# A change to a kernel

A Trainium2 kernel in raw Bass. Each change is traced through the code before it is run; then its result is given, and at the end why.

## The inputs

The reference program's inputs, by name, type and shape:

~~~text
x: float32 [1250, 768]
src: int32 [20000]
dst: int32 [20000]
L0_gnn_W1: float32 [1024, 768]
L0_gnn_att_src1: float32 [8, 128]
L0_gnn_att_dst1: float32 [8, 128]
L0_gnn_b1: float32 [1024]
L0_gnn_W2: float32 [768, 1024]
L0_gnn_att_src2: float32 [1, 768]
L0_gnn_att_dst2: float32 [1, 768]
L0_gnn_b2: float32 [768]
L0_mix_ln1_g: float32 [768]
L0_mix_ln1_b: float32 [768]
L0_mix_qkv_w: float32 [768, 2304]
L0_mix_qkv_b: float32 [2304]
L0_mix_w_orf: float32 [12, 64, 384]
L0_mix_proj_w: float32 [768, 768]
L0_mix_proj_b: float32 [768]
L0_mix_ln2_g: float32 [768]
L0_mix_ln2_b: float32 [768]
L0_mix_fc1_w: float32 [768, 3072]
L0_mix_fc1_b: float32 [3072]
L0_mix_fc2_w: float32 [3072, 768]
L0_mix_fc2_b: float32 [768]
L0_ffn_P: float32 [8, 768, 16]
L0_ffn_C: float32 [8, 64, 16]
L0_ffn_W1: float32 [8, 64, 16, 32]
L0_ffn_b1: float32 [8, 64, 32]
L0_ffn_W2: float32 [8, 64, 32, 16]
L0_ffn_b2: float32 [8, 64, 16]
L0_ffn_G1: float32 [128, 256]
L0_ffn_g1b: float32 [256]
L0_ffn_G2: float32 [256, 768]
L0_ffn_g2b: float32 [768]
L1_gnn_W1: float32 [768, 768]
L1_gnn_a_src1: float32 [8, 96]
L1_gnn_a_dst1: float32 [8, 96]
L1_gnn_b1: float32 [768]
L1_gnn_W2: float32 [768, 768]
L1_gnn_a_src2: float32 [1, 768]
L1_gnn_a_dst2: float32 [1, 768]
L1_gnn_b2: float32 [768]
L1_mix_W_qkv: float32 [768, 2304]
L1_mix_W_proj: float32 [768, 768]
L1_mix_b_proj: float32 [768]
L1_mix_gamma: float32 [768]
L1_mix_beta: float32 [768]
L1_mix_random_features: float32 [256, 64]
L1_ffn_w_in: float32 [512, 768]
L1_ffn_g_in: float32 [768]
L1_ffn_w_out: float32 [768, 256]
L1_ffn_g_out: float32 [256]
~~~

## The kernel

This version passes the check below. Parts that the changes do not touch are left out, as marked.

~~~python
from contextlib import ExitStack, contextmanager
import numpy as np
import concourse.bass as bass
from concourse import mybir
F32 = mybir.dt.float32
BF16 = mybir.dt.bfloat16
F32R = mybir.dt.float32r
F16 = mybir.dt.float16
I32 = mybir.dt.int32
I16 = mybir.dt.int16
ACT = mybir.ActivationFunctionType
ALU = mybir.AluOpType
AX = mybir.AxisListType
N = 1250
E = 20000
D = 768
NT = 10
TP = N // NT
KB = D // 128
# ... lines 20 to 26 left out
WS = 5
OX = 3
OW = 3
EB = 4
NEG = -3.0e38
ES, ER, EM, EH = 8, 16, 64, 32
# ... lines 33 to 38 left out
    def __init__(self, nc, name):
        self.nc, self.name, self.sems = nc, name, []
# ... lines 41 to 43 left out
    def sb(self, name, shape, dt=F32):
        return self.ctx.enter_context(self.nc.sbuf_tensor(f"{self.name}_{name}", shape, dt))
    def ps(self, name, shape, dt=F32):
        return self.ctx.enter_context(self.nc.psum_tensor(f"{self.name}_{name}", shape, dt))
    def sem(self, name):
        s = self.nc.alloc_semaphore(f"{self.name}_{name}")
        self.sems.append(s)
        return s
# ... lines 52 to 57 left out
    def __init__(self, eng, sem, base=0):
        self.eng, self.sem, self.base, self.n = eng, sem, base, 0
    def done(self, ins):
        self.n += 1
        return ins.then_inc(self.sem, 1)
    def wait(self):
        self.eng.wait_ge(self.sem, self.base + self.n)
# ... lines 65 to 72 left out
def kblocks(ap2d):
    return ap2d.rearrange("(kb p) n -> p kb n", p=128)
def split_tile(dve, full, parts, t, split):
    cols = slice(t * TP, (t + 1) * TP)
# ... lines 77 to 79 left out
def edge_norm_stage(nc, ident, src, dst, lower, key_off, key_val, adj_d, eps, x_d, normed_d, gain_cols, shift_cols, yT):
    with Stage(nc, "edge") as S:
# ... lines 82 to 85 left out
        ones = S.sb("ones", [TP, TP])
# ... lines 87 to 102 left out
        stats, mv = S.sb("stats", [TP, NT, 2, 6]), S.sb("mv", [TP, NT, 2])
        std, rstd = S.sb("std", [TP, 2, NT]), S.sb("rstd", [TP, 2, NT])
        var2, epst = S.sb("var2", [TP, NT]), S.sb("epst", [TP, 1])
        tps = S.ps("tps", [128, 2, 512])
        x_ld, gains_ld, eps_set = [S.sem("x_ld0"), S.sem("x_ld1")], S.sem("gains_ld"), S.sem("eps_set")
        var_ready, var2_ready, std_ready, rstd_ready = (S.sem(s) for s in ("var_ready", "var2_ready", "std_ready", "rstd_ready"))
        normed, y_ready, turned, full_ready, high_done, low_done, stored = (S.sem(s) for s in (
            "normed", "y_ready", "turned", "full_ready", "high_done", "low_done", "stored"))
        norm_chain, std2_ready = S.sem("norm_chain"), S.sem("std2_ready")
# ... lines 112 to 119 left out
        def tile_at(i, first):
            at = [FIRST + 5 * (t // 2) + 11 + 2 * (t % 2) for t in range(NT)]
            return at.index(i - first) if i - first in at else None
# ... lines 123 to 125 left out
        FIRST = 3
        END = FIRST + 33 + 11
# ... lines 128 to 355 left out
def performer_stage(nc, name, y_parts, w_d, bias_cols, vbias_d, feat_d, per_head, m, scale, eps, out_d, edges=None, scan=None):
# ... lines 357 to 384 left out
        w_ld, w_high, w_split, o_st = S.sem("w_ld"), S.sem("w_high"), S.sem("w_split"), S.sem("o_st")
# ... lines 386 to 643 left out
def proj_stage(nc, name, ident, attn_d, w_d, bias_d, xn_d, x_d, sum_d, eps, gain, shift, yT, ahead=(), more_shift_d=None):
# ... lines 645 to 651 left out
        bias = S.sb("bias", [TP, D])
# ... lines 653 to 655 left out
        mv = S.sb("mv", [TP, NT, 2])
        std = S.sb("std", [TP, NT])
        rstd = S.sb("rstd", [TP, NT])
        epst = S.sb("epst", [TP, 1])
        full = S.sb("full", [128, 2, KB, TP]) if turn else None
        tps = S.ps("tps", [128, 2, 1024])
# ... lines 662 to 664 left out
        w_ld, bias_ld = S.sem("w_ld"), S.sem("bias_ld")
        rows_ld, chain = S.sem("rows_ld"), S.sem("chain")
        turned, kept, h_done, h_read, var_ready, std_ready = (S.sem(s) for s in (
            "turned", "kept", "h_done", "h_read", "var_ready", "std_ready"))
# ... lines 669 to 806 left out
        bias = S.sb("bias", [128, ob_n])
        ps = S.ps("ps", [128, 2, 1536])
        w_ld = [S.sem("w_ld0"), S.sem("w_ld1")]
        bias_ld, w_high, w_split, done, kept = (S.sem(s) for s in ("bias_ld", "w_high", "w_split", "done", "kept"))
# ... lines 811 to 890 left out
def dense_add_stage(nc, name, ident, xT, kb_n, w_d, bias_cols, sum_d, out_d, ahead=(), more_bias_d=None):
    ob_n = KB
    AS = 3
    with Stage(nc, name) as S:
        w = S.sb("w", [128, 2, kb_n, 128])
        bias = S.sb("bias", [128, ob_n])
# ... lines 897 to 899 left out
        ps = S.ps("ps", [128, 1536])
        tps = S.ps("tps", [128, 1536])
        w_ld = [S.sem("w_ld0"), S.sem("w_ld1")]
        acc_ld, stored = ([S.sem(f"{s}{u}") for u in range(AS)] for s in ("acc_ld", "stored"))
        bias_ld, done, kept, turned, summed = (S.sem(s) for s in ("bias_ld", "done", "kept", "turned", "summed"))
        ahead_ld, biased = S.sem("ahead_ld"), S.sem("biased")
        with nc.Block() as block:
# ... lines 907 to 955 left out
            def _(act):
                act.wait_ge(biased, 1)
                for g in range(ob_n):
                    for c, (c0, cn) in enumerate(CHUNKS):
# ... lines 960 to 962 left out
                        act.activation(y[:, g % 2, c0:c0 + cn], ps[:, c0:c0 + cn], ACT.Identity,
                                       bias=bias[:, g:g + 1]).then_inc(kept, 1)
# ... lines 965 to 977 left out
def mask_stage(nc, ident, adj_d, mask_d, counts_d):
    half = NT // 2
    with Stage(nc, "mask") as S:
# ... lines 981 to 983 left out
        tps = S.ps("tps", [128, 2, 2048])
# ... lines 985 to 987 left out
        with nc.Block() as block:
# ... lines 989 to 1017 left out
            def _(dve):
# ... lines 1019 to 1022 left out
                for s in range(NT):
                    if s + 1 < NT:
                        add(s + 1)
                    dve.wait_ge(turned, s + 1)
                    dve.tensor_scalar(mask[:, :, s * TP:(s + 1) * TP],
# ... lines 1028 to 1034 stand in the diff
    hh = max(heads // 2, 1)
    with Stage(nc, name) as S:
# ... lines 1037 to 1044 stand in the diff
        rows = S.sb("rows", [heads * NT, TP])
        tps = S.ps("tps", [128, 2, 1024])
# ... lines 1047 to 1051 left out
        w_ld, att_ld, bias_ld = [S.sem(f"w_ld{u}") for u in range(WS)], S.sem("att_ld"), S.sem("bias_ld")
        w_high, w_split, x_high = S.sem("w_high"), S.sem("w_split"), S.sem("x_high")
        x_ready, exp_ready, low_ready, chain = S.sem("x_ready"), S.sem("exp_ready"), S.sem("low_ready"), S.sem("chain")
# ... lines 1055 to 1060 stand in the diff
            @block.sync
            def _(sp):
                if not plain:
                    move_rows(sp, bias[:], row_bcast(bias_d, TP), bias_ld)
                for t in range(NT):
# ... lines 1066 to 1068 left out
                    if t == 1:
                        for kb in range(kb_n):
                            if kb >= WS:
                                sp.wait_ge(w_split, kb - WS + 1)
# ... lines 1073 to 1081 stand in the diff
                sp.dma_start(rows_d[0:heads * N].rearrange("(a n) -> a n", n=TP), rows[:]).then_inc(stored, 16)
                sp.wait_ge(stored, 16)
                if ahead:
# ... lines 1085 to 1090 stand in the diff
            @block.tensor
            def _(pe):
                def turn_tile(t):
# ... lines 1094 to 1098 left out
                        pe.wait_ge(kept, t - 1)
                    for kb in range(kb_n):
                        ins = pe.transpose(tps[:, t % 2, kb * 128:kb * 128 + TP], x[:, t % XS, kb * 128:(kb + 1) * 128],
                                           ident[0:TP, 0:TP])
                    ins.then_inc(turned, 1)
                turn_tile(0)
                for t in range(NT):
                    if t + 1 < NT:
# ... lines 1107 to 1110 left out
                    for c in range(2):
                        cols = slice(c * half, (c + 1) * half)
                        for kb in range(kb_n):
                            if t == 0 and c == 0:
                                pe.wait_ge(w_split, kb + 1)
                            for n, (xp, wp) in enumerate(((xT_hi, w_lo), (xT_lo, w_hi), (xT_hi, w_hi))):
                                ins = pe.matmul(hps[0:TP, t % 2, c * 512:c * 512 + half], xp[:, t % 2, kb, :],
# ... lines 1118 to 1123 stand in the diff
            @block.scalar
            def _(act):
# ... lines 1126 to 1132 left out
                def exp_low(t):
                    act.wait_ge(low_ready, t + 1)
                    act.activation(neg[:, t % 2, :], neg[:, t % 2, :], ACT.Exp).then_inc(exp_ready, 1)
                def high(t):
# ... lines 1137 to 1139 left out
                    act.copy(xT_hi[:, t % 2], turned_tile(t)).then_inc(x_high, 1)
# ... lines 1141 to 1144 left out
                for kb in range(kb_n):
                    act.wait_ge(w_ld[kb % WS], 16 * (kb // WS + 1))
# ... lines 1147 to 1159 left out
                act.copy(rows[:], tps[0:heads * NT, 0, 0:TP]).then_inc(rows_kept, 1)
            @block.vector
            def _(dve):
                steps_done = Chain(dve, chain)
                def terms(t):
# ... lines 1165 to 1170 left out
                    for r, to in enumerate((a_s, a_d)):
                        dve.tensor_reduce(to[:, :, t], prod[:, r, :].rearrange("p (h c) -> p h c", h=heads),
                                          AX.X, ALU.add).then_inc(reduced, 1)
                    dve.wait_ge(reduced, 2 * t + 2)
                def prepare(t):
# ... lines 1176 to 1181 left out
                    else:
                        dve.tensor_scalar(neg[:, t % 2, :], xt, 0.0, None, ALU.min).then_inc(low_ready, 1)
# ... lines 1184 to 1187 left out
                        steps_done.done(dve.tensor_scalar(neg[:, t % 2, :], neg[:, t % 2, :], -1.0, None, ALU.add))
                        steps_done.wait()
                        dve.tensor_tensor(xt, xt, neg[:, t % 2, :], ALU.add).then_inc(x_ready, 1)
                def low(t):
# ... lines 1192 to 1197 stand in the diff
                    prepare(1)
                low(0)
                for kb in range(kb_n):
                    dve.wait_ge(w_high, kb + 1)
                    dve.tensor_tensor(w_lo[:, kb, :], w[:, kb % WS, :], w_hi[:, kb, :].bitcast(F32),
                                      ALU.subtract).then_inc(w_split, 1)
                dve.wait_ge(att_ld, 64)
                for t in range(NT):
                    if not plain and t + 2 < NT:
                        prepare(t + 2)
                    if t:
# ... lines 1209 to 1223 stand in the diff
    def __init__(self, S, mask, rows_d, heads, mx, room=None, slots=2):
        self.rows_d, self.heads, self.mx, self.slots = rows_d, heads, mx, slots
        self.mask_d = None if len(mask.shape) == 3 else mask
        if room is not None:
            self.mask, self.row, self.sums = room
        else:
            self.mask = mask if self.mask_d is None else S.sb("mask", [TP, NT, N], BF16)
            self.row = S.sb("row", [TP, slots, N])
            self.sums = S.sb("sums", [TP, 2, N], BF16)
        self.top = S.sb("top", [TP, 2, NT])
        self.mask_ld, self.row_ld = S.sem("mask_ld"), [S.sem("row_ld0"), S.sem("row_ld1")]
        self.top_done, self.scanned, self.paced = S.sem("top_done"), S.sem("scanned"), S.sem("paced")
# ... lines 1236 to 1248 left out
    def tiles(self, dve, hd, u, d0, d1):
        for d in range(d0, d1):
            dve.tensor_tensor_reduce(self.sums[:, d % 2, :], self.mask[:, d, :], self.row[:, u, :], 1.0, NEG,
                                     ALU.add, ALU.max, self.top[:, u, d:d + 1]).then_inc(self.top_done, 1)
# ... lines 1253 to 1255 left out
    def finish(self, dve, hd, u):
        dve.tensor_copy(self.mx[:, bass.ds(hd, 1), :], self.top[:, u:u + 1, :]).then_inc(self.scanned, 1)
# ... lines 1258 to 1261 left out
def gat_shift_stage(nc, name, ident, heads, a_s, a_d, mx, a_s02, shift_d, scan=None):
    with Stage(nc, name) as S:
        m = S.sb("m", [TP, heads, NT])
        shift = S.sb("shift", [TP, 2, heads, NT])
        rows = S.sb("rows", [heads * NT, 2, TP])
        tps = S.ps("tps", [128, 2, 512])
# ... lines 1268 to 1303 left out
def gat_attend_stage(nc, name, adj, heads, width, h, a_s, a_s02, shift_d, out_d, h_d=None, base_d=None, bias_d=None):
# ... lines 1305 to 1476 left out
def one_head_project_stage(nc, name, ident, x_d, k, act_kind, bias_d, w_d, asrc_d, adst_d, mask_d, h_hi, h_lo, a_s08, a_s02, sh):
    kb_n = k // 128
    half = D // 2
    early = NT - 2
    with Stage(nc, name) as S:
# ... lines 1482 to 1484 left out
        neg = S.sb("neg", [TP, 2, k]) if act_kind == "elu" else None
        bias = S.sb("bias", [TP, k])
# ... lines 1487 to 1493 left out
        ones = S.sb("ones", [TP, TP])
        ends = S.sb("ends", [TP, 2])
        a_s, a_d = S.sb("a_s", [TP, NT]), S.sb("a_d", [TP, NT])
        top = S.sb("top", [TP, 2, NT])
        mx, m, low_shift = S.sb("mx", [TP, NT]), S.sb("m", [TP, NT]), S.sb("low_shift", [TP, NT])
        high_shift = S.sb("high_shift", [TP, NT])
        tps = S.ps("tps", [128, 2, 1024])
        hps = S.ps("hps", [128, 2, 1024])
        x_ld = [S.sem(f"x_ld{u}") for u in range(OX)]
        w_ld = [S.sem(f"w_ld{u}") for u in range(OW)]
        att_ld, bias_ld, mask_ld = S.sem("att_ld"), S.sem("bias_ld"), S.sem("mask_ld")
        w_high, w_split, x_high = S.sem("w_high"), S.sem("w_split"), S.sem("x_high")
# ... lines 1506 to 1520 left out
        with nc.Block() as block:
# ... lines 1522 to 1627 left out
            def _(dve):
# ... lines 1629 to 1701 left out
                dve.scalar_tensor_tensor(out=low_shift[:], in0=a_d[:], scalar=0.2, in1=m[:],
                                         op0=ALU.mult, op1=ALU.subtract).then_inc(shift_ready, 1)
                dve.tensor_tensor(high_shift[:], a_d[:], m[:], ALU.subtract).then_inc(shift_ready, 1)
# ... lines 1705 to 1709 left out
def one_head_attend_stage(nc, name, ident, counts_d, h_hi, h_lo, a_s08, a_s02, sh, base_d, x, mv, eps=None, xT=None, bit=None):
    groups = [(0, 3), (3, 3), (6, 3), (9, 1)]
    units = [(g, s) for g in range(len(groups)) for s in range(NT)]
    count = len(units)
    US, PR = 4, 6 if bit is not None else 8
# ... lines 1715 to 1717 left out
    with Stage(nc, name) as S:
# ... lines 1719 to 1724 left out
        if norm:
            xn = S.sb("xn", [TP, 4, D])
            std, rstd, epst = S.sb("std", [TP, NT]), S.sb("rstd", [TP, NT]), S.sb("epst", [TP, 1])
# ... lines 1728 to 1743 stand in the diff
            "u_done", "e_done", "p_done", "hi_done", "lo_done", "p_used"))
# ... lines 1745 to 1758 stand in the diff
            return s, slice(t0 * TP, (t0 + tn) * TP), tn * TP
        def wait_used(eng, i):
            g, s = units[i]
            if s == NT - 1:
                eng.wait_ge(o_done, sum(groups[g]))
            else:
                eng.wait_ge(p_used, g * (NT - 1) + s + 1)
        with nc.Block() as block:
            @block.sync
            def _(sp):
                for s in range(NT // 2):
                    rows = slice(2 * s, 2 * s + 2)
                    move_rows(sp, counts[:, rows, :], tokens(counts_d)[:, rows, :], counts_ld[s])
                for g, (t0, tn) in enumerate(groups):
# ... lines 1773 to 1782 stand in the diff
                    t, c = q // 2, q % 2
# ... lines 1784 to 1791 left out
                for i in range(count):
# ... lines 1793 to 1807 left out
                    if s < NT - 1:
# ... lines 1809 to 1820 stand in the diff
            @block.scalar
            def _(act):
                def keep(q):
                    t, c = q // 2, q % 2
                    act.wait_ge(turned, q + 1)
                    act.copy(xT[:, c * KB // 2:(c + 1) * KB // 2, t * TP:(t + 1) * TP],
                             tps[:, q % 2, 0:KB // 2 * 128].rearrange("p (kb n) -> p kb n", kb=KB // 2)[:, :, 0:TP]).then_inc(xT_kept, 1)
                def root(g):
                    t0, tn = groups[g]
                    act.wait_ge(var_ready, t0 + tn)
                    act.activation(std[:, t0:t0 + tn], mv[:, t0:t0 + tn, 1], ACT.Sqrt, bias=epst[:, 0:1]).then_inc(std_ready, 1)
# ... lines 1832 to 1856 stand in the diff
                        act.wait_ge(u_done, i + 1)
                        act.activation(e[:, i % US, 0:wd], e[:, i % US, 0:wd], ACT.Exp, bias=a_s02[:, s:s + 1]).then_inc(e_done, 1)
                    if 0 < i <= count:
# ... lines 1860 to 1862 left out
                        if j >= PR:
                            wait_used(act, j - PR)
                        act.copy(hi[:, j % PR, 0:wd], e[:, j % US, 0:wd]).then_inc(hi_done, 1)
                    if bit is not None:
# ... lines 1867 to 1881 stand in the diff
                        keep(i - 29)
# ... lines 1883 to 1891 left out
            def _(dve):
                steps_done = Chain(dve, chain)
                def evict(g):
# ... lines 1895 to 1907 left out
                    for t in range(t0, t0 + tn):
# ... lines 1909 to 1912 left out
                        dve.bn_aggr(mv[:, t, :], stats[:, t, :, :]).then_inc(var_ready, 1)
                def normalise(g):
                    t0, tn = groups[g]
                    dve.wait_ge(std_ready, g + 1)
                    steps_done.done(dve.reciprocal(rstd[:, t0:t0 + tn], std[:, t0:t0 + tn]))
                    steps_done.wait()
                    for t in range(t0, t0 + tn):
                        if t >= 4:
                            dve.wait_ge(turned, 2 * (t - 4) + 2)
# ... lines 1922 to 1988 stand in the diff
                        if i >= US:
# ... lines 1990 to 2000 left out
                    if 0 <= i - 2 < count:
                        j = i - 2
                        s, cols, wd = span(j)
                        dve.wait_ge(hi_done, j + 1)
# ... lines 2005 to 2028 stand in the diff
                        normalise(i // NT - 2)
# ... lines 2030 to 2033 left out
def router_stage(nc, ident, xT, p_d, c_d, w1_d, b1_d, z_parts_d, w1_parts_d, b1_parts_d, w_parts_d, wT, g2_cols, g2_d):
    sm = ES * EM
    with Stage(nc, "router") as S:
# ... lines 2037 to 2042 left out
        top = S.sb("top", [TP, 2, ES, 8])
# ... lines 2044 to 2060 left out
        with nc.Block() as block:
            @block.sync
            def _(sp):
                sp.dma_start(pw[:], kblocks(p_d)).then_inc(p_ld, 16)
# ... lines 2065 to 2338 left out
    groups = [(0, 4), (4, 3), (7, 3)]
# ... lines 2340 to 2346 left out
        xn = S.sb("xn", [TP, NT, D])
        stats, mv = S.sb("stats", [TP, NT, 2, 6]), S.sb("mv", [TP, NT, 2])
        std, rstd, epst = S.sb("std", [TP, NT]), S.sb("rstd", [TP, NT]), S.sb("epst", [TP, 1])
        gps = S.ps("gps", [128, 2, 512])
        ops = S.ps("ops", [128, 2, 1024])
        tps = S.ps("tps", [128, 2, 512])
        part_ld = [S.sem(f"part_ld{g}") for g in range(len(groups))]
        w_ld, b_ld, const_set = S.sem("w_ld"), S.sem("b_ld"), S.sem("const_set")
        combined, up_done, gel_done, down_done, x_ready = (S.sem(s) for s in (
            "combined", "up_done", "gel_done", "down_done", "x_ready"))
        var_ready, std_ready, normed, turned, high_done, kept = (S.sem(s) for s in (
            "var_ready", "std_ready", "normed", "turned", "high_done", "kept"))
# ... lines 2359 to 2517 left out
        ssq, std, rstd = S.sb("ssq", [TP, NT]), S.sb("std", [TP, NT]), S.sb("rstd", [TP, NT])
        epst, unround = S.sb("epst", [TP, 1]), S.sb("unround", [TP, 1])
        junk = S.sb("junk", [TP, 2, H])
        amax, ascale = S.sb("amax", [TP, NT]), S.sb("ascale", [TP, NT])
# ... lines 2522 to 2526 left out
        tps = S.ps("tps", [128, 2, 1024], BF16)
# ... lines 2528 to 2531 left out
        std_ready, v_ready, q_ready, out_ready, stored, back_ready = (S.sem(s) for s in (
            "std_ready", "v_ready", "q_ready", "out_ready", "stored", "back_ready"))
# ... lines 2534 to 2689 left out
def gat_one_head(nc, name, ident, x_d, k, act_kind, bias_d, w_d, asrc_d, adst_d, counts_d, mask_d, base_d, x_of, mv_of,
                 eps=None, xT_of=None, bit_of=None):
    with ExitStack() as ctx:
        h_hi, h_lo = (ctx.enter_context(nc.sbuf_tensor(f"{name}_{s}", [TP, NT, D + 2], F32R)) for s in ("h_hi", "h_lo"))
        sh = ctx.enter_context(nc.sbuf_tensor(f"{name}_sh", [TP, 2, N], F32))
        a_s08, a_s02 = (ctx.enter_context(nc.sbuf_tensor(f"{name}_{s}", [TP, NT], F32)) for s in ("a_s08", "a_s02"))
        one_head_project_stage(nc, f"{name}proj", ident, x_d, k, act_kind, bias_d, w_d, asrc_d, adst_d, mask_d,
                               h_hi, h_lo, a_s08, a_s02, sh)
        x, mv = x_of(), mv_of()
        xT = xT_of() if xT_of is not None else None
        bit = bit_of() if bit_of is not None else None
# ... lines 2701 to 2703 left out
def gps_two_layers(nc, inp, out_d):
    def dram(name, shape, dt=F32):
        return nc.dram_tensor(name, shape, dt).ap()
    xn_d, attn_d, sum_d, x2_d = (dram(s, [N, D]) for s in ("xn_d", "attn_d", "sum_d", "x2_d"))
    counts_d = dram("counts_d", [N, N], I16)
    h0_d, h1_d = dram("h0_d", [N, 8 * 129]), dram("h1_d", [N, 8 * 97])
# ... lines 2710 to 2713 left out
    rows_d, shift_d = dram("rows_d", [8 * N]), dram("shift_d", [2, 8 * N])
    z_parts_d = dram("z_parts_d", [3, 128, N], BF16)
    w1_parts_d = dram("w1_parts_d", [3, 128, EM * EH], BF16)
    b1_parts_d = dram("b1_parts_d", [3, ES, EM * EH], BF16)
# ... lines 2718 to 2723 stand in the diff
        return sb(ctx, f"{name}_hi", [128, KB, N], F32R), sb(ctx, f"{name}_lo", [128, KB, N], F32R)
# ... lines 2725 to 2730 stand in the diff
            key_val = sb(ctx, "key_val", [TP, EC])
            parts = high_low(ctx, "y0")
            edge_norm_stage(nc, ident, inp["src"], inp["dst"], inp["lower"], key_off, key_val, adj_flat, 1e-5,
                            inp["x"], xn_d, inp["L0_mix_ln1_g"], inp["L0_mix_ln1_b"], parts)
# ... lines 2735 to 2740 left out
        with ExitStack() as graph:
            with ExitStack() as mlp:
# ... lines 2743 to 2749 left out
                dense_add_stage(nc, "fc2", ident, hidden, 4 * KB, inp["L0_mix_fc2_w"], inp["L0_mix_fc2_b"], sum_d, sum_d,
                                ahead=[(counts[:], tokens(counts_d))], more_bias_d=inp["L0_gnn_b2"])
            gat_shift_stage(nc, "gat00shift", ident, 8, a_s, a_d, mx, a_s02, shift_d)
            gat_attend_stage(nc, "gat00att", counts, 8, 128, None, a_s, a_s02, shift_d, g1a_d, h_d=h0_d)
        with ExitStack() as layer:
            with ExitStack() as ffn:
                with ExitStack() as ctx:
# ... lines 2757 to 2762 left out
                    router_stage(nc, ident, xT, inp["L0_ffn_P"], inp["L0_ffn_C"], inp["L0_ffn_W1"], inp["L0_ffn_b1"],
                                 z_parts_d, w1_parts_d, b1_parts_d, w_parts_d, wT, inp["L0_ffn_g2b"], g2_d)
                    expert_stage(nc, z_parts_d, w1_parts_d, b1_parts_d, w_parts_d, inp["spread"], inp["L0_ffn_W2"],
                                 inp["L0_ffn_b2"], wT, comb_d, g2_d, x1)
                parts = high_low(layer, "y1")
# ... lines 2768 to 2774 stand in the diff
            counts = sb(graph, "counts1", [TP, NT, N], I16)
            proj_stage(nc, "proj1", ident, attn_d, inp["L1_mix_W_proj"], inp["L1_mix_b_proj"], xn_d, x2_d, sum_d,
                       1e-5, inp["L1_mix_gamma"], inp["L1_mix_beta"], None, ahead=[(counts[:], tokens(counts_d))], more_shift_d=inp["L1_gnn_b2"])
            gat_shift_stage(nc, "gat10shift", ident, 8, a_s, a_d, mx, a_s02, shift_d)
            gat_attend_stage(nc, "gat10att", counts, 8, 96, None, a_s, a_s02, shift_d, g1b_d, h_d=h1_d)
        with ExitStack() as ctx:
            x3, _, bit = gat_one_head(nc, "gat11", ident, g1b_d, D, "elu", inp["L1_gnn_b1"], inp["L1_gnn_W2"],
                                      inp["L1_gnn_a_src2"], inp["L1_gnn_a_dst2"], counts_d, mask_d, sum_d,
# ... lines 2783 to 2789 stand in the diff
def layout(inputs):
# ... lines 2791 to 2830 left out
~~~

## The check

Each version is built for the chip and then run in the instruction-level simulator with its race detector on. The run must end, and the outputs must be finite and agree with the reference within bounds. A version can fail by a data race, a semaphore race, a deadlock, NaN or inf, wrong values, a read of memory that it has not written, or a refusal by the build. The simulator fills memory that was never written with NaN and refuses most reads of bytes that still belong to an earlier tile. The race detector takes semaphore waits and drains, with what follows from them, as order. Queue order serves between TensorE's matmuls and transposes, except in the row-tile case below; on another engine it does not order a compute instruction's write after an earlier compute instruction's read, whatever the distance. It also counts as data races, when nothing orders them, two engines on one PSUM bank and 32-partition quadrant, reads included; two matmuls from different row tiles of one tiling mode into one bank and quadrant; and two Pool instructions in which different Q7 cores both read or both write the same 16 partitions, the cores being counted from each operand's start partition. A wait on an engine's compute instruction covers its earlier compute instructions. Most reads of SBUF or PSUM bytes last written under another tensor's name are refused, padding included.

## Change 1, to the kernel above

~~~diff
--- before.py
+++ after.py
@@ -1028,7 +1028,7 @@
                                       tps[0:TP, s % 2, 0:NT * 128].rearrange("p (d n) -> p d n", d=NT)[:, :, 0:TP],
                                       0.0, NEG, ALU.is_equal, ALU.mult).then_inc(kept, 1)
 def gat_project_stage(nc, name, ident, x_d, k, act_kind, bias_d, w_d, heads, width, asrc_d, adst_d, h, a_s, a_d, rows_d,
-                      ahead=(), h_d=None):
+                      ahead=(), h_d=None, ternary=None):
     kb_n = k // 128
     oc = heads * width
     half = oc // 2
@@ -1037,8 +1037,9 @@
         w = S.sb("w", [128, WS, oc])
         w_hi, w_lo = S.sb("w_hi", [128, kb_n, oc], F32R), S.sb("w_lo", [128, kb_n, oc], F32R)
         x = S.sb("x", [TP, XS, k])
-        neg = S.sb("neg", [TP, 2, k])
-        bias = S.sb("bias", [TP, k])
+        if act_kind is not None:
+            neg = S.sb("neg", [TP, 2, k])
+            bias = S.sb("bias", [TP, k])
         xT_hi, xT_lo = S.sb("xT_hi", [128, 2, kb_n, TP], F32R), S.sb("xT_lo", [128, 2, kb_n, TP], F32R)
         att = S.sb("att", [TP, 2, oc])
         prod = S.sb("prod", [TP, 2, oc])
@@ -1055,6 +1056,12 @@
         turned, kept, h_done, h_kept, reduced = (S.sem(s) for s in ("turned", "kept", "h_done", "h_kept", "reduced"))
         rows_turned, rows_kept, stored, ones_set = (S.sem(s) for s in ("rows_turned", "rows_kept", "stored", "ones_set"))
         plain = act_kind is None
+        if ternary is not None:
+            tw = [S.sb(f"tw{r}", [128, kn * cols]) for r, (_, kn, cols) in enumerate(ternary.weights)]
+            tq = [S.sb(f"tq{r}", [128, kn * cols], BF16) for r, (_, kn, cols) in enumerate(ternary.weights)]
+            tabs, tscale, tones = S.sb("tabs", [128, 2]), S.sb("tscale", [128, 2]), S.sb("tones", [128, 128])
+            tw_ld, tabs_done, tmean_done, tq_ready, tq_st, tones_set = (S.sem(s) for s in (
+                "tw_ld", "tabs_done", "tmean_done", "tq_ready", "tq_st", "tones_set"))
         def turned_tile(t):
             return tps[:, t % 2, 0:kb_n * 128].rearrange("p (kb n) -> p kb n", kb=kb_n)[:, :, 0:TP]
         with nc.Block() as block:
@@ -1073,9 +1080,16 @@
                             sp.dma_start(w[:, kb % WS, :], w_d[kb * 128:(kb + 1) * 128, :]).then_inc(w_ld[kb % WS], 16)
                         move_rows(sp, att[:, 0, :], row_bcast(asrc_d, TP), att_ld)
                         move_rows(sp, att[:, 1, :], row_bcast(adst_d, TP), att_ld)
+                        if ternary is not None:
+                            for r, (tw_d, kn, cols) in enumerate(ternary.weights):
+                                sp.dma_start(tw[r][:].rearrange("p (k n) -> p k n", k=kn), kblocks(tw_d)).then_inc(tw_ld, 16)
                 if h_d is not None:
                     sp.wait_ge(ones_set, 1)
                     for t in range(NT):
+                        if ternary is not None and t == 8:
+                            for r, (_, kn, cols) in enumerate(ternary.weights):
+                                sp.wait_ge(tq_ready, r + 1)
+                                sp.dma_start(ternary.rounded_d[r], tq[r][:]).then_inc(tq_st, 16)
                         sp.wait_ge(h_kept, t + 1)
                         move_rows(sp, h_d[t * TP:(t + 1) * TP, :], h[:, t].rearrange("p h w -> p (h w)"), h_st)
                 sp.wait_ge(rows_kept, 1)
@@ -1085,6 +1099,8 @@
                     sp.wait_ge(ahead_ld, 32 * len(ahead))
                 if h_d is not None:
                     sp.wait_ge(h_st, 32 * NT)
+                if ternary is not None:
+                    sp.wait_ge(tq_st, 32)
             @block.gpsimd
             def _(pool):
                 nc.gpsimd.memset(h[:, :, :, width:width + 1], 1.0).then_inc(ones_set, 1)
@@ -1118,6 +1134,11 @@
                                                 wp[:, kb, cols], start=(kb == 0 and n == 0),
                                                 stop=(kb == kb_n - 1 and n == 2))
                     ins.then_inc(h_done, 1)
+                    if ternary is not None and t == 4:
+                        pe.wait_ge(tones_set, 1)
+                        for r in range(2):
+                            pe.wait_ge(tabs_done, r + 1)
+                            pe.matmul(tps[:, 0, 1022 + r:1023 + r], tones[:], tabs[:, r:r + 1], start=True, stop=True).then_inc(tmean_done, 1)
                 pe.wait_ge(reduced, NT * 2)
                 pe.transpose(tps[0:heads * NT, 0, 0:TP], a_s[:].rearrange("p h t -> p (h t)"),
                              ident[0:TP, 0:TP]).then_inc(rows_turned, 1)
@@ -1192,6 +1213,26 @@
                     dve.wait_ge(x_high, t + 1)
                     dve.tensor_tensor(xT_lo[:, t % 2], turned_tile(t), xT_hi[:, t % 2].bitcast(F32),
                                       ALU.subtract).then_inc(kept, 1)
+                def ternary_sums():
+                    for r in range(2):
+                        dve.wait_ge(tw_ld, 32)
+                        dve.tensor_reduce(tabs[:, r:r + 1], tw[r][:], AX.X, ALU.add, apply_absolute_value=True).then_inc(tabs_done, 1)
+                def ternary_scales():
+                    dve.wait_ge(tmean_done, 2)
+                    for r, (_, kn, cols) in enumerate(ternary.weights):
+                        steps_done.done(dve.tensor_scalar(ternary.wmean[:, r:r + 1], tps[:, 0, 1022 + r:1023 + r],
+                                                          1.0 / (kn * 128 * cols), 1e-5, ALU.mult, ALU.max))
+                    steps_done.wait()
+                    steps_done.done(dve.reciprocal(tscale[:], ternary.wmean[:]))
+                    steps_done.wait()
+                def ternary_round(r):
+                    steps_done.done(dve.tensor_scalar(tw[r][:], tw[r][:], tscale[:, r:r + 1], ROUND, ALU.mult, ALU.add))
+                    steps_done.wait()
+                    steps_done.done(dve.tensor_scalar(tw[r][:], tw[r][:], ROUND, 1.0, ALU.subtract, ALU.min))
+                    steps_done.wait()
+                    dve.tensor_scalar(tq[r][:], tw[r][:], -1.0, None, ALU.max).then_inc(tq_ready, 1)
+                if ternary is not None:
+                    dve.memset(tones[:], 1.0).then_inc(tones_set, 1)
                 if not plain:
                     dve.wait_ge(bias_ld, 32)
                     prepare(0)
@@ -1209,15 +1250,24 @@
                         low(t)
                     if t >= 2:
                         terms(t - 2)
+                    if ternary is not None and t == 4:
+                        ternary_sums()
+                    if ternary is not None and t == 6:
+                        ternary_scales()
+                    if ternary is not None and t in (6, 7):
+                        ternary_round(t - 6)
                 terms(NT - 2)
                 terms(NT - 1)
 ROUND = 1.5 * 2.0 ** 23
+class Ternary:
+    def __init__(self, win_d, wout_d, rounded_d, wmean):
+        self.weights = ((win_d, KB, 2 * wout_d.shape[0]), (wout_d, wout_d.shape[0] // 128, D))
+        self.rounded_d, self.wmean = rounded_d, wmean
 class BitRows:
-    def __init__(self, sb, win_d, wout_d, gin_d):
-        self.weights = ((win_d, KB, 2 * wout_d.shape[0]), (wout_d, wout_d.shape[0] // 128, D))
+    def __init__(self, sb, ternary, gin_d):
+        self.weights, self.wmean, self.rounded_d = ternary.weights, ternary.wmean, ternary.rounded_d
         self.gin_d = gin_d
         self.quantised = [sb(f"w{k}q", [128, kb_n, cols], BF16) for k, (_, kb_n, cols) in enumerate(self.weights)]
-        self.wmean = sb("wmean", [128, 2])
         self.q = sb("q", [TP, NT, D], BF16)
         self.amax = sb("amax", [TP, NT])
 class MaxScan:
@@ -1728,16 +1778,11 @@
             tps = S.ps("tps", [128, 2, 512])
         if bit is not None:
             xn, gin = S.sb("xn", [TP, 3, D]), S.sb("gin", [TP, D])
-            w = S.sb("w", [128, KB * bit.weights[0][2]])
-            std, rstd, epst = S.sb("std", [TP, 2, NT]), S.sb("rstd", [TP, 2, NT]), S.sb("epst", [TP, 2])
-            var2, both_rstd, shift = S.sb("var2", [TP, NT]), S.sb("both_rstd", [TP, NT]), S.sb("shift", [TP, NT])
-            ascale, unround, ones = S.sb("ascale", [TP, NT]), S.sb("unround", [TP, 1]), S.sb("ones", [128, 128])
-            wabs, wscale = S.sb("wabs", [128, 2]), S.sb("wscale", [128, 2])
-            mps = S.ps("mps", [128, 2])
-            w_ld, gin_ld, wsum_done, wmean_done, w_ready = (S.sem(s) for s in (
-                "w_ld", "gin_ld", "wsum_done", "wmean_done", "w_ready"))
-            var2_ready, std2_ready, scale_ready, v_ready, q_ready = (S.sem(s) for s in (
-                "var2_ready", "std2_ready", "scale_ready", "v_ready", "q_ready"))
+            std, rstd, epst = S.sb("std", [TP, NT]), S.sb("rstd", [TP, NT]), S.sb("epst", [TP, 1])
+            shift, ascale = S.sb("shift", [TP, NT]), S.sb("ascale", [TP, NT])
+            rounding, unround = S.sb("rounding", [TP, 1]), S.sb("unround", [TP, 1])
+            w_ld, gin_ld, scale_ready, top_ready, rounded, v_ready, q_ready = (S.sem(s) for s in (
+                "w_ld", "gin_ld", "scale_ready", "top_ready", "rounded", "v_ready", "q_ready"))
         counts_ld = [S.sem(f"counts_ld{s}") for s in range(NT // 2)]
         x_ld = [S.sem(f"x_ld{g}") for g in range(len(groups))]
         u_done, e_done, p_done, hi_done, lo_done, p_used = (S.sem(s) for s in (
@@ -1745,14 +1790,14 @@
         o_done, o_read, var_ready, std_ready, chain = (S.sem(s) for s in ("o_done", "o_read", "var_ready", "std_ready", "chain"))
         normed, turned, xT_kept, eps_set = (S.sem(s) for s in ("normed", "turned", "xT_kept", "eps_set"))
         def group_at(i, first):
-            g = (i - first - NT - PR) // NT
-            return g if (i - first - NT - PR) % NT == 0 and 0 <= g < len(groups) else None
+            g = (i - first - NT - 3) // NT
+            return g if (i - first - NT - 3) % NT == 0 and 0 <= g < len(groups) else None
         def tile_at(i, first):
             for g, (t0, tn) in enumerate(groups):
-                if 0 <= i - first - (g + 1) * NT - PR < tn:
-                    return t0 + i - first - (g + 1) * NT - PR
+                if 0 <= i - first - (g + 1) * NT - 3 < tn:
+                    return t0 + i - first - (g + 1) * NT - 3
             return None
-        END = 5 * NT + PR + 11
+        END = 5 * NT + 17
         def span(i):
             g, s = units[i]
             t0, tn = groups[g]
@@ -1773,10 +1818,9 @@
                     move_rows(sp, x[:, t0:t0 + tn, :], tokens(base_d)[:, t0:t0 + tn, :], x_ld[g])
                 if bit is not None:
                     move_rows(sp, gin[:], row_bcast(bit.gin_d, TP), gin_ld)
-                    for r, (w_d, kb_n, cols) in enumerate(bit.weights):
-                        if r:
-                            sp.wait_ge(w_ready, r)
-                        sp.dma_start(w[:, 0:kb_n * cols].rearrange("p (k n) -> p k n", k=kb_n), kblocks(w_d)).then_inc(w_ld, 16)
+                    for r in range(2):
+                        sp.dma_start(bit.quantised[r].rearrange("p k n -> p (k n)"), bit.rounded_d[r]).then_inc(w_ld, 16)
+                    sp.wait_ge(w_ld, 32)
             @block.tensor
             def _(pe):
                 def turn(q):
@@ -1809,12 +1853,6 @@
                         ins.then_inc(p_used, 1)
                     if norm and i >= 2 * NT and i % NT < 6:
                         turn((i // NT - 2) * 6 + i % NT)
-                    if bit is not None and i in (8, 18):
-                        r = i // NT
-                        if r == 0:
-                            pe.wait_ge(eps_set, 4)
-                        pe.wait_ge(wsum_done, r + 1)
-                        pe.matmul(mps[:, r:r + 1], ones[:], wabs[:, r:r + 1], start=True, stop=True).then_inc(wmean_done, 1)
                 if norm:
                     for q in range(12, 2 * NT):
                         turn(q)
@@ -1832,25 +1870,26 @@
                 def bit_root(g):
                     t0, tn = groups[g]
                     act.wait_ge(var_ready, t0 + tn)
-                    act.activation(std[:, 0, t0:t0 + tn], mv[:, t0:t0 + tn, 1], ACT.Sqrt, bias=epst[:, 0:1]).then_inc(std_ready, 1)
-                def bit_root2(g):
-                    t0, tn = groups[g]
-                    act.wait_ge(var2_ready, g + 1)
-                    act.activation(std[:, 1, t0:t0 + tn], var2[:, t0:t0 + tn], ACT.Sqrt, bias=epst[:, 1:2]).then_inc(std2_ready, 1)
+                    act.activation(std[:, t0:t0 + tn], mv[:, t0:t0 + tn, 1], ACT.Sqrt, bias=epst[:, 0:1],
+                                   scale=1.0 + 1e-6).then_inc(std_ready, 1)
                 def bit_norm(t):
                     g = t // 3
                     act.wait_ge(scale_ready, g + 1)
                     if t >= 3:
                         act.wait_ge(q_ready, t - 2)
-                    act.activation(xn[:, t % 3, :], x[:, t, :], ACT.Identity, scale=both_rstd[:, t:t + 1],
+                    act.activation(xn[:, t % 3, :], x[:, t, :], ACT.Identity, scale=rstd[:, t:t + 1],
                                    bias=shift[:, t:t + 1]).then_inc(normed, 1)
                 def bit_round(t):
+                    act.wait_ge(top_ready, t // 3 + 1)
+                    act.activation(xn[:, t % 3, :], xn[:, t % 3, :], ACT.Identity, scale=ascale[:, t:t + 1],
+                                   bias=rounding[:, 0:1]).then_inc(rounded, 1)
+                def bit_integers(t):
                     act.wait_ge(v_ready, t + 1)
                     act.activation(bit.q[:, t, :], xn[:, t % 3, :], ACT.Identity, bias=unround[:, 0:1]).then_inc(q_ready, 1)
                 if norm:
                     act.wait_ge(eps_set, 1)
                 if bit is not None:
-                    act.wait_ge(eps_set, 4)
+                    act.wait_ge(eps_set, 3)
                 for i in range(END if bit is not None else count + 1):
                     if i < count:
                         s, cols, wd = span(i)
@@ -1867,15 +1906,15 @@
                         g = group_at(i, 2)
                         if g is not None:
                             bit_root(g)
-                        g = group_at(i, 4)
-                        if g is not None:
-                            bit_root2(g)
-                        t = tile_at(i, 6)
+                        t = tile_at(i, 4)
                         if t is not None:
                             bit_norm(t)
                         t = tile_at(i, 8)
                         if t is not None:
                             bit_round(t)
+                        t = tile_at(i, 10)
+                        if t is not None:
+                            bit_integers(t)
                     if norm and i in (20, 30, 40):
                         root(i // NT - 2)
                     if norm and 29 <= i < 35:
@@ -1922,67 +1961,37 @@
                         dve.wait_ge(var_ready, t + 1)
                         dve.tensor_scalar(xn[:, t % 4, :], x[:, t, :], mv[:, t, 0:1], rstd[:, t:t + 1],
                                           ALU.subtract, ALU.mult).then_inc(normed, 1)
-                def weight_sum(r):
-                    _, kb_n, cols = bit.weights[r]
-                    dve.wait_ge(w_ld, 16 * (r + 1))
-                    dve.tensor_reduce(wabs[:, r:r + 1], w[:, 0:kb_n * cols], AX.X, ALU.add, apply_absolute_value=True).then_inc(wsum_done, 1)
-                def weight_step(r, k):
-                    _, kb_n, cols = bit.weights[r]
-                    wt = w[:, 0:kb_n * cols]
-                    if k == 0:
-                        dve.wait_ge(wmean_done, r + 1)
-                        steps_done.done(dve.tensor_scalar(bit.wmean[:, r:r + 1], mps[:, r:r + 1], 1.0 / (kb_n * 128 * cols), 1e-5,
-                                                          ALU.mult, ALU.max))
-                        steps_done.wait()
-                        steps_done.done(dve.reciprocal(wscale[:, r:r + 1], bit.wmean[:, r:r + 1]))
-                        steps_done.wait()
-                        steps_done.done(dve.tensor_scalar(wt, wt, wscale[:, r:r + 1], ROUND, ALU.mult, ALU.add))
-                    elif k == 1:
-                        steps_done.wait()
-                        steps_done.done(dve.tensor_scalar(wt, wt, ROUND, 1.0, ALU.subtract, ALU.min))
-                    else:
-                        steps_done.wait()
-                        dve.tensor_scalar(bit.quantised[r].rearrange("p k n -> p (k n)"), wt, -1.0, None, ALU.max).then_inc(w_ready, 1)
-                def bit_var(g):
+                def bit_scale(g):
                     tiles = slice(groups[g][0], sum(groups[g]))
                     dve.wait_ge(std_ready, g + 1)
-                    steps_done.done(dve.reciprocal(rstd[:, 0, tiles], std[:, 0, tiles]))
-                    steps_done.wait()
-                    steps_done.done(dve.tensor_tensor(var2[:, tiles], rstd[:, 0, tiles], rstd[:, 0, tiles], ALU.mult))
-                    steps_done.wait()
-                    dve.tensor_tensor(var2[:, tiles], var2[:, tiles], mv[:, tiles, 1], ALU.mult).then_inc(var2_ready, 1)
-                def bit_scale(g):
-                    tiles = slice(groups[g][0], sum(groups[g]))
-                    dve.wait_ge(std2_ready, g + 1)
-                    steps_done.done(dve.reciprocal(rstd[:, 1, tiles], std[:, 1, tiles]))
-                    steps_done.wait()
-                    steps_done.done(dve.tensor_tensor(both_rstd[:, tiles], rstd[:, 0, tiles], rstd[:, 1, tiles], ALU.mult))
-                    steps_done.wait()
-                    dve.scalar_tensor_tensor(out=shift[:, tiles], in0=mv[:, tiles, 0], scalar=-1.0, in1=both_rstd[:, tiles],
+                    steps_done.done(dve.reciprocal(rstd[:, tiles], std[:, tiles]))
+                    steps_done.wait()
+                    dve.scalar_tensor_tensor(out=shift[:, tiles], in0=mv[:, tiles, 0], scalar=-1.0, in1=rstd[:, tiles],
                                              op0=ALU.mult, op1=ALU.mult).then_inc(scale_ready, 1)
-                def bit_rows(t):
+                def bit_largest(t):
                     v = xn[:, t % 3, :]
                     dve.wait_ge(normed, t + 1)
                     steps_done.done(dve.tensor_tensor(v, v, gin[:], ALU.mult))
                     steps_done.wait()
                     steps_done.done(dve.tensor_reduce(bit.amax[:, t:t + 1], v, AX.X, ALU.max, apply_absolute_value=True))
-                    steps_done.wait()
-                    steps_done.done(dve.tensor_scalar(bit.amax[:, t:t + 1], bit.amax[:, t:t + 1], 1e-5, None, ALU.max))
-                    steps_done.wait()
-                    steps_done.done(dve.reciprocal(ascale[:, t:t + 1], bit.amax[:, t:t + 1]))
-                    steps_done.wait()
-                    steps_done.done(dve.tensor_scalar(ascale[:, t:t + 1], ascale[:, t:t + 1], 127.0, None, ALU.mult))
-                    steps_done.wait()
-                    steps_done.done(dve.tensor_scalar(v, v, ascale[:, t:t + 1], ROUND, ALU.mult, ALU.add))
-                    steps_done.wait()
+                def bit_tops(g):
+                    tiles = slice(groups[g][0], sum(groups[g]))
+                    steps_done.wait()
+                    steps_done.done(dve.tensor_scalar(bit.amax[:, tiles], bit.amax[:, tiles], 1e-5, None, ALU.max))
+                    steps_done.wait()
+                    steps_done.done(dve.reciprocal(ascale[:, tiles], bit.amax[:, tiles]))
+                    steps_done.wait()
+                    dve.tensor_scalar(ascale[:, tiles], ascale[:, tiles], 127.0, None, ALU.mult).then_inc(top_ready, 1)
+                def bit_clip(t):
+                    v = xn[:, t % 3, :]
+                    dve.wait_ge(rounded, t + 1)
                     dve.tensor_scalar(v, v, ROUND + 127.0, ROUND - 128.0, ALU.min, ALU.max).then_inc(v_ready, 1)
                 if norm:
                     dve.memset(epst[:], eps).then_inc(eps_set, 1)
                 if bit is not None:
-                    dve.memset(epst[:, 0:1], 1e-5).then_inc(eps_set, 1)
-                    dve.memset(epst[:, 1:2], 1e-6).then_inc(eps_set, 1)
+                    dve.memset(epst[:], 1e-5 * 1e-6).then_inc(eps_set, 1)
+                    dve.memset(rounding[:], ROUND).then_inc(eps_set, 1)
                     dve.memset(unround[:], -ROUND).then_inc(eps_set, 1)
-                    dve.memset(ones[:], 1.0).then_inc(eps_set, 1)
                 for i in range(END if bit is not None else count + 2):
                     if i < count:
                         s, cols, wd = span(i)
@@ -2005,24 +2014,22 @@
                         dve.tensor_tensor(lo[:, j % PR, 0:wd], e[:, j % US, 0:wd], hi[:, j % PR, 0:wd].bitcast(F32),
                                           ALU.subtract).then_inc(lo_done, 1)
                     if bit is not None:
-                        if i in (10, 21):
-                            weight_sum(i // NT - 1)
-                        if i in (13, 14, 15, 24, 25, 26):
-                            weight_step(i // NT - 1, (i - 13) % 11)
                         g = group_at(i, 0)
                         if g is not None:
                             evict(g)
                         g = group_at(i, 3)
                         if g is not None:
-                            bit_var(g)
-                        g = group_at(i, 5)
-                        if g is not None:
                             bit_scale(g)
-                        t = tile_at(i, 7)
+                        t = tile_at(i, 5)
                         if t is not None:
                             if t == 0:
                                 dve.wait_ge(gin_ld, 32)
-                            bit_rows(t)
+                            bit_largest(t)
+                            if t + 1 == sum(groups[t // 3]):
+                                bit_tops(t // 3)
+                        t = tile_at(i, 9)
+                        if t is not None:
+                            bit_clip(t)
                     if norm and i in (18, 28, 38):
                         evict(i // NT - 1)
                     if norm and i in (22, 32):
@@ -2718,6 +2725,7 @@
     w_parts_d = dram("w_parts_d", [ES, 2 * EM, N], F16)
     comb_d = dram("comb_d", [EG, ES * ER, N])
     g2_d = dram("g2_d", [D])
+    rounded_d = [dram(f"rounded{r}_d", [128, cols], BF16) for r, cols in enumerate((KB * 512, 2 * D))]
     def sb(ctx, name, shape, dt=F32, side="left"):
         return ctx.enter_context(nc.sbuf_tensor(name, shape, dt, side=side))
     def high_low(ctx, name):
@@ -2725,6 +2733,7 @@
     with ExitStack() as top:
         ident = sb(top, "ident", [128, 128])
         a_s, a_d, a_s02, mx = (sb(top, s, [TP, 8, NT]) for s in ("a_s", "a_d", "a_s02", "mx"))
+        ternary = Ternary(inp["L1_ffn_w_in"], inp["L1_ffn_w_out"], rounded_d, sb(top, "wmean", [128, 2]))
         load_rows_stage(nc, "ident", inp["ident"], ident[:])
         with ExitStack() as ctx:
             key_off = sb(ctx, "key_off", [TP, EC], I32)
@@ -2768,7 +2777,7 @@
                 mix_stage(nc, ident, comb_d, inp["L0_ffn_G1"], inp["L0_ffn_g1b"], inp["L0_ffn_G2"], x1, 1e-5,
                           x2_d, xn_d, parts)
             gat_project_stage(nc, "gat10proj", ident, xn_d, D, None, None, inp["L1_gnn_W1"], 8, 96,
-                              inp["L1_gnn_a_src1"], inp["L1_gnn_a_dst1"], None, a_s, a_d, rows_d, h_d=h1_d)
+                              inp["L1_gnn_a_src1"], inp["L1_gnn_a_dst1"], None, a_s, a_d, rows_d, h_d=h1_d, ternary=ternary)
             performer_stage(nc, "perf1", parts, inp["L1_mix_W_qkv"], None, None, inp["L1_mix_random_features"], False, 256,
                             1.0, 1e-6, attn_d, scan=(mask_d, rows_d, 8, mx))
         with ExitStack() as graph:
@@ -2783,7 +2792,7 @@
                                       lambda: sb(ctx, "x3", [TP, NT, D], side="right"),
                                       lambda: sb(ctx, "mv3", [TP, NT, 2], side="right"),
                                       bit_of=lambda: BitRows(lambda s, shape, dt=F32: sb(ctx, f"bitrows_{s}", shape, dt, side="right"),
-                                                             inp["L1_ffn_w_in"], inp["L1_ffn_w_out"], inp["L1_ffn_g_in"]))
+                                                             ternary, inp["L1_ffn_g_in"]))
             bitlinear_stage(nc, ident, x3, bit, inp["L1_ffn_g_out"], out_d)
 def columns(a):
     return a.reshape(-1, 128).T
~~~

### Trace

1. Hunks in order.
- `gat_project_stage` gains `ternary`; `neg` and `bias` exist only when `act_kind` is set.
- New `tw0/1`, `tq0/1`, `tabs`, `tscale`, `tones` and six semaphores.
- SP loads `tw`, stores `tq` at `t == 8`, and waits `tq_st` 32.
- PE at `t == 4` issues two matmuls into `tps[:, 0, 1022 + r]`.
- DVE gets `ternary_sums` (t=4), `ternary_scales` (t=6) and `ternary_round` (t=6, 7).
- `Ternary` and `BitRows` share `wmean` and `rounded_d`.
- The attend stage loses its weight work, `mps` and the second root. The offset PR becomes 3, `END` becomes 67, and the row quantising is split between DVE and ACT.
- The top level adds `rounded{r}_d` and `wmean`, and passes `ternary` to `gat10proj` and to `BitRows`.

2. Are `neg` and `bias` touched in the plain call? The bias load sits under `if not plain`, and so do `prepare(0)`, `prepare(1)` and `prepare(t + 2)`. No printed plain path names them.

3. Space in `gat10proj`, per partition.
- w 15360, w_hi and w_lo 36864, xT pair 12000, att and prod 12288, h 31040, y1 parts 60000. These sum to 167552.
- rows, ident, a_s, a_d, a_s02 and mx add about 2300.
- tw is 12288 + 6144, tq is 6144 + 3072, and the small ones about 530, so 28178.
- The total is about 198030 plus `XS` times 3072. Three slots give about 207250 and four about 210320, against about 208 KiB. `XS` is in a left-out line, so this is close but not shown to overflow.

4. Can the weight loads block? In SP's `t == 1` branch they follow w and att with no new wait. `tw_ld` receives 16 twice, and `dve.wait_ge(tw_ld, 32)` takes only the full sum, so both transfers have landed. SP's store waits `tq_ready` 1 and 2, which come from DVE trips 6 and 7. SP sits there only after all x loads are issued, and the printed lines show no engine waiting on an h store before the end. There is no cycle.

5. DVE ordering on `tw`. The reduce reads `tw[r]`, and a later in-place `tensor_scalar` writes it. Between them PE waits `tabs_done`, increments `tmean_done`, and DVE waits `tmean_done` 2. That orders the write after the reads. The three rounding steps are separated by `steps_done.wait()`. SP reads `tq[r]` after `tq_ready` r+1, and nothing rewrites it. `tscale` is read after its own wait.

6. The matmuls: `tones` [128,128] against `tabs[:, r:r+1]`, fp32, K=128 and M=128, output [128,1] in PSUM. That is legal. Where is column 1022? `tps` is [128, 2, 1024] fp32 and a bank holds 512, so slot 0 covers two banks and column 1022 is in the second. `turned_tile` with kb_n=6 places kb=4 at 512:637 and kb=5 at 640:765, in that same second bank. The column is disjoint but the bank is shared.

7. Is the matmul write itself ordered against readers of tile 4 in slot 0? PE waits `tabs_done`, issued on DVE in trip 4 after `low(4)`. `low(4)` waited `x_high` 5, so ACT's copy of tile 4 is finished too. Tile 6 is not transposed until PE trip 5. The write is ordered. Later fp32 transposes write other columns, and clearing bits leaves the data, so the sum survives.

8. Is DVE's read of column 1022 ordered against PE's later transposes? Trip 6 on DVE runs:
- `low(6)`, which takes `kept` from 6 to 7;
- `terms(4)`;
- `ternary_scales()`, which reads `tps[:, 0, 1022 + r:1023 + r]`.

PE at trip 7 calls `turn_tile(8)`, again slot 0, guarded by `pe.wait_ge(kept, t - 1)`, that is `kept` ≥ 7. `low(6)` alone satisfies it, and that comes before the read. Its kb=4 and kb=5 transposes write the second bank of slot 0 on partitions 0 to 127.

9. Could another wait close it? A PE wait would have to be met by the read itself or by something DVE issues after it, such as `tq_ready`, `kept` 8, or `reduced` from `terms(5)`.
- `tq_ready` is waited only by SP, late.
- `kept` 8 is needed by the matmuls of tile 7 and by `turn_tile(9)`, both after `turn_tile(8)`.
- `reduced` is waited by PE only at NT * 2.
- PE's wait for `h_kept` before trip 6 concerns an earlier tile, and a slot release on x depends on turning.

Lines 1094 to 1098 and 1107 to 1110 are partly hidden, but a wait on a later DVE event there would be needed, and nothing printed hints at one. ACT's `high(8)`, after `turned` 9, is another unordered reader of the bank. The Trainium skill's PSUM page says different engines on one bank and quadrant collide even at disjoint columns, so disjoint columns are no defence.

10. Tile 6's own readers: DVE's read follows `low(6)`, which waited `turned` and `x_high` for tile 6. That pair is ordered, so only tile 8 is exposed.

11. The attend stage. The new root is sqrt(var(1 + 1e-6) + 1e-11), which equals the product of the two old roots. `eps_set` receives three increments and ACT waits 3. `evict(0)` is at i=13, while the last `lo` of group 0 is issued at i=11, so `o_done` can come.

12. xn slots: `bit_norm(3)` waits `q_ready` 1. `bit_tops(0)` runs with t=2 at i=20, and `bit_round(0)` at ACT i=21 waits `top_ready` 1. `bit_clip` waits `rounded` t+1. The last `bit_integers(9)` is at i=53, below 67. `amax` and `ascale` are chained. `wmean` is written in `gat10proj` under its own name.

13. Weighing: the bank shared between DVE's read of the mean and PE's transpose of tile 8 has no ordering wait in the printed code, on any schedule. Space is tight but rests on `XS`. The remaining places trace clean. The forecast is a data race reported as a PSUM bank conflict in `gat10proj`.

Verdict before the run: it fails with a data race (chance of passing: 17 in 100).

### Result

The version failed with a data race.

~~~text
PsumBankConflict: PSUM bank conflict (core 0): PE WRITE(gat10proj_tps) and the earlier DVE READ(gat10proj_tps) both use PSUM bank 1, partitions 0-31, and nothing orders them: the earlier instruction is DVE instruction #2153 and engine PE is only synchronized with DVE instructions through #2147.
Prior Instruction I-14551 : DVE TensorScalarPtr out=[dt.float32@wmean_set+1:[[2, 128], [1, 1]]] in=[dt.float32@gat10proj_tps_set+1023:[[2048, 128], [1, 1]], 0.000005086263020833333, 0.00001] op0=AluOpType.mult reverse0=False op1=AluOpType.max reverse1=False apply_transpose=False is_tensor_scalar_addr=False is_scalar_tensor_tensor=False is_tensor_tensor_scan=False negate_second_output=False  update:S[gat10proj_chain]++1
Current Instruction I-14280 :  PE Matmult out=[dt.float32@gat10proj_tps_set+512:[[2048, 128], [1, 125]]] in=[dt.float32@ident_set:[[128, 125], [1, 125]], dt.float32@gat10proj_x_set+512:[[3072, 125], [1, 128]]] start_tensor_calc=True stop_tensor_calc=True is_transpose=True tile_size=(128, 128) tile_position=(0, 0) 
~~~

## Trying a fix

Step 8 found it: the message's `gat10proj_tps` column 1023 is the `r = 1` read, DVE #2153; PE's write at offset 512 is tile 8's kb=4 transpose. PE is synchronized only through #2147, likely `low(6)`. The read must precede the instruction that raises `kept` to 7.

~~~diff
--- before.py
+++ after.py
@@ -1212,4 +1212,6 @@
                 def low(t):
                     dve.wait_ge(x_high, t + 1)
+                    if ternary is not None and t == 6:
+                        ternary_scales()
                     dve.tensor_tensor(xT_lo[:, t % 2], turned_tile(t), xT_hi[:, t % 2].bitcast(F32),
                                       ALU.subtract).then_inc(kept, 1)
@@ -1253,6 +1255,4 @@
                     if ternary is not None and t == 4:
                         ternary_sums()
-                    if ternary is not None and t == 6:
-                        ternary_scales()
                     if ternary is not None and t in (6, 7):
                         ternary_round(t - 6)
~~~

After `x_high` reaches 7, tile 6's transposes and ACT's copy are finished, so the mean reads are ordered behind them. They now precede the subtraction that raises `kept` to 7, which PE awaits before tile 8. `tmean_done` comes from PE's trip 4, before tile 6 is turned, so no cycle arises. Space and counts do not change. The remaining risk is a fault hidden by this one, chiefly in the rewritten attend stage. Chance of passing: 83 in 100.

The patched version passed the check.

The run confirms that the reads placed ahead of the subtraction leave no reported race; the patched version was not run on a chip. It cures the fault. It orders a little more than the fault needs: `kept` 7 now also waits for the reciprocal and its chain waits, which touch no PSUM. A semaphore raised by the reads and awaited before `turn_tile(8)` would also serve. "likely `low(6)`" rests on left-out lines 1165 to 1170.

## Why change 1 failed

The deciding rule, two engines on one bank and quadrant need an order even at disjoint columns, comes from the Trainium skill's PSUM page and from the message. Before the change, DVE's printed read of a turned tile in this loop was `low(t)` itself, whose own increment of `kept` freed the slot. On a chip the same overlap is unguarded: where the accesses meet, the page gives `PSUM_COLLISION`, and the read can return wrong data.

The trace in hindsight. The forecast before the first run was right, and by the real cause. Step 8 decided it, and step 6 supplied the shared bank.

Step 3 left `XS` open; the message's x row of 3072 elements settles it as four, the step's figure of about 210320 bytes, under about 208 KiB. Step 9 rested partly on left-out lines; the message bears it out, since no wait had ordered PE after the read. Step 10 is wrong in a detail: `low(6)` waits only for `x_high`, and tile 6's transposes are covered through ACT's copy, whose wait for `turned` is not printed (lines 1137 to 1139). The fix rests on that same wait. Step 1 says that `END` becomes 67, but with `bit` set `PR` is 6, so it was 67 before as well. Step 9's second suspect, ACT's `high(8)` copy against the same read, was not reported. The patched version does not have it, since `turned` 9 now follows `kept` 7 and so the reads.

To carry over. When a small result is parked in spare columns of a PSUM bank that other instructions use, check that its reader is ordered against every other engine's access to that bank and quadrant. The reader can come before the increment that frees the slot, or raise a semaphore that the next user awaits; disjoint columns alone are no order.
